# A change to a kernel

A Trainium2 kernel in raw Bass. Each change is traced through the code before it is run; then its result is given, and at the end why.

## The inputs

From the reference program:

~~~python
kernel_name = 'mk_pixart_resid_d1_seqx_r4_b2ca75'
~~~

The reference program's inputs, by name, type and shape:

~~~text
x: float32 [2, 1024, 256]
cond_1024: float32 [2, 256]
ctx_1024: float32 [2, 77, 256]
L0_xcond_attn1_wq: float32 [256, 1024]
L0_xcond_attn1_wk: float32 [256, 1024]
L0_xcond_attn1_wv: float32 [256, 1024]
L0_xcond_attn1_wo: float32 [1024, 256]
L0_xcond_attn1_bo: float32 [256]
L0_xcond_attn2_wq: float32 [256, 1024]
L0_xcond_attn2_wk: float32 [256, 1024]
L0_xcond_attn2_wv: float32 [256, 1024]
L0_xcond_attn2_wo: float32 [1024, 256]
L0_xcond_attn2_bo: float32 [256]
L0_xcond_ff_w1: float32 [256, 2048]
L0_xcond_ff_b1: float32 [2048]
L0_xcond_ff_w2: float32 [1024, 256]
L0_xcond_ff_b2: float32 [256]
L0_xcond_norm1_w: float32 [256, 512]
L0_xcond_norm1_b: float32 [512]
L0_xcond_norm2_w: float32 [256, 512]
L0_xcond_norm2_b: float32 [512]
L0_xcond_norm3_w: float32 [256, 512]
L0_xcond_norm3_b: float32 [512]
L0_ffn_w1: float32 [1024, 256]
L0_ffn_b1: float32 [1024]
L0_ffn_w2: float32 [256, 1024]
L0_ffn_b2: float32 [256]
~~~

## The kernel

This version passes the check below. Parts that the changes do not touch are left out, as marked.

~~~python
from collections import namedtuple
from contextlib import ExitStack
import concourse.bass as bass
from concourse import mybir
ALU = mybir.AluOpType
ACT = mybir.ActivationFunctionType
AX_X = mybir.AxisListType.X
F32 = mybir.dt.float32
F16 = mybir.dt.float16
BF16 = mybir.dt.bfloat16
P = 128
B, S, D = 2, 1024, 256
CTX = 77
H, DH = 16, 64
INNER = H * DH
F = 1024
KC = D // P
TPB = S // P
NT = B * TPB
NP = H // 2
FC = F // P
HALF = 512
TPH = HALF // P
VW = 2 * DH + 1
VP = VW + 1
WS = 64.0
RING = 4
SUM_AT = 5
CREDIT = 2
UNITS = B * NP
CROSS_REST = (True, True, True, True)
# ... lines 32 to 38 stand in the diff
Q_HI, Q_LO, K_HI, K_LO = range(4)
def cross_slots(m):
    return [[(-1, ("out", 0)), (1, m[0][0]), (1, m[0][1])],
            [(-1, ("out", 1)), (1, m[1][0]), (1, m[1][1]), (2, ("q", 0))],
            [(1, ("row", 0)), (1, ("row", 1)), (2, ("q", 1))],
# ... lines 44 to 46 left out
class Attention:
    def __init__(self, ai, name, keys):
        self.ai, self.name, self.keys = ai, name, keys
        self.ks = min(keys, P)
        self.kt = keys // self.ks
        self.kpc = min(self.kt, 2)
        self.groups = self.kt // self.kpc
        self.chunks = 4 * self.groups
        self.k_parts, self.v_tiles, self.max_parts = (2, 4, 2) if self.kt > 1 else (1, 1, 1)
        self.qk_items = 2 + self.k_parts
        self.restacked = ("k", self.k_parts - 1)
# ... lines 58 to 63 stand in the diff
    def chunk(self, c):
        return c // (2 * self.groups), (c // self.groups) % 2, c % self.groups
    def rest_on_pool(self, g, c):
        if self.kt > 1:
# ... lines 68 to 73 left out
class Schedule:
    def __init__(self, AT):
        self.AT, self.steps, self.last = AT, [], {}
        self.turn, self.outer, self.items = 0, 0, [0, 0]
        self.outer_banks = (2,)
    def bank(self, inner):
# ... lines 80 to 84 left out
    def add(self, kind, ai=0, g=0, what=None, c=None, bank=None):
        if kind == "item":
            self.items[ai] += 1
            bank = bank or self.bank(what[0] in ("max", "row"))
        elif kind in ("proj", "normT") and bank is None:
            bank = self.bank(kind == "normT" and len(self.outer_banks) > 1)
        step = Step(kind, ai, g, what, c, bank, self.last.get(bank), self.items[ai])
        if bank is not None:
            self.last[bank] = step
        self.steps.append(step)
        return step
    def proj(self, ai, b, half, t, bank=None):
        return self.add("proj", ai, 8 * b + 4 * half + 3, (b, half, t), None, bank)
    def norm(self, kind, n, bank=None):
        return self.add(kind, 0, n, bank=bank)
    def extras(self, ai, g, c):
        tile = 2 * (g % 4)
        if ai == 0:
# ... lines 103 to 112 left out
            else:
                for t, slots in ((0, (4, 6, 8, 8, 9)), (1, (9, 11, 12, 12, 13))):
                    if c == slots[0]:
                        self.proj(0, 0, 1, tile + t)
# ... lines 117 to 122 stand in the diff
                for v, what in self.boundary.get(c, ()):
                    self.add("item", 1, v, what)
# ... lines 125 to 134 left out
                        self.norm("lo", first + tile - 1)
# ... lines 136 to 138 left out
                    self.norm("norm", first + tile)
# ... lines 140 to 142 left out
                    self.norm("normT", first + tile)
                    self.norm("hi", first + tile)
                    self.norm("norm", first + tile + 1)
                if c == 1:
                    self.norm("lo", first + tile)
                    self.norm("normT", first + tile + 1)
                    self.norm("hi", first + tile + 1)
                if c == 2 and g in (4, 12):
                    self.norm("lo", first + tile + 1)
# ... lines 152 to 154 left out
        ai = a.ai
# ... lines 156 to 175 left out
    def attention(self):
# ... lines 177 to 189 left out
        for i, what in enumerate([("q", 0), ("q", 1), ("k", 0), ("k", 1)]):
# ... lines 191 to 197 left out
        put(slots, 13, 1, m[1][0], ("row", 0), m[1][1])
        for i in (14, 15, 16):
            put(slots, i, 1, *m[1][2 * (i - 13):2 * (i - 12)])
# ... lines 201 to 208 stand in the diff
                         7: [(1, ("q", 1))], 8: [(1, ("k", 0))], 9: [(0, n[0][0])], 10: [(0, n[0][1]), (0, n[1][0])],
                         11: [(0, ("row", 0)), (0, n[1][1])], 12: [(0, ("row", 1)), (0, ("v", 0))]}
        for g in range(UNITS):
            self.unit(a, g, slots if g else first)
        self.add("scores", 1, 0, c=0)
# ... lines 214 to 238 left out
def build(nc, x, cond, ctx_in, w, out):
    AT = [Attention(0, "self", S), Attention(1, "cross", CTX)]
# ... lines 241 to 244 left out
    with es:
        def sb(name, shape, dt):
            return es.enter_context(nc.sbuf_tensor(name, shape, dt))
        def ps(name, shape, dt=F32):
            return es.enter_context(nc.psum_tensor(name, shape, dt))
        def sem(name):
            return es.enter_context(nc.semaphore(name))
        xr = sb("residual", [P, NT, D], F32)
        hT = sb("hT", [P, 2, KC, B * S], F16)
        W = sb("weights", [P, 4, 2, 2048], F16)
        OT = sb("attn_outT", [P, NP, 2, S], F16)
        HB = sb("head_operands", [P, 2, 2, 4, S], F16)
        ST = sb("qk_pairs", [P, 4, S], F16)
        VB = sb("values", [P, 2, TPB, 2, VP], F16)
        E = sb("exps", [P, RING, 1024], F32)
        R = sb("exps_rest", [P, RING, 1024], F16)
        stage = sb("stage", [P, 2, 2048], F32)
# ... lines 262 to 268 left out
        ctxT = sb("ctxT", [P, 2, KC, B, 80], F16)
        identf = sb("identf", [P, P], F32)
        identb = sb("identb", [P, P], BF16)
        ones = sb("ones", [P, P], F32)
        condT = sb("condT", [P, KC, B], F32)
        ncol = sb("norm_cols", [P, 3, 4, B], F32)
        fcol = sb("ff_b1_cols", [P, 16], F32)
        acol = sb("ff_b1_cols_ws", [P, FC], F32)
# ... lines 277 to 284 left out
        nrm = sb("normed", [P, 2, D], F32)
        hf = sb("h_full", [P, 2, KC, P], F32)
        epsc = sb("eps_col", [P, 1], F32)
        mhalf = sb("minus_half", [P, 1], F32)
# ... lines 289 to 294 stand in the diff
        gc = sb("gelu_cols", [P, 9, NT], F32)
        aw = sb("ternary_cols", [P, 2, 8], F32)
        outb = sb("out_tile", [P, 2, D], F32)
        raw = OT[:, :, :, :].rearrange("p a b c -> p (a b c)").bitcast(F32).rearrange("p (i n) -> p i n", i=4)
        nw = E[:, :, :].rearrange("p i (k n) -> p i k n", k=KC)
        emb = R[0:B, :, :].rearrange("b a n -> b (a n)").bitcast(F32)[:, 0:3 * 2 * D].rearrange("b (i n) -> b i n", i=3)
        condr = E[0:B, RING - 1, P:P + D]
        fbr = E[0:16, RING - 1, 0:P]
        nbr = stage[0:B, 0, 0:3 * 512].rearrange("b (i n) -> b i n", i=3)
        cst = stage[0:CTX, 1, 0:B * D].rearrange("s (b d) -> s b d", b=B)
        WU = W[:, 0:2, :, :].rearrange("p a h n -> p (a h n)").rearrange("p (h k n) -> p h k n", h=2, k=KC)
        WD = W[:, 2, :, :].rearrange("p h (f n) -> p h f n", f=FC)
# ... lines 307 to 312 left out
        QT = free_ot[:, 0:KC * B * S].bitcast(BF16).rearrange("p (k n) -> p k n", k=KC)
        U = free_ot[:, KC * B * S:KC * B * S + 2 * TPH * D].bitcast(F32).rearrange("p (t d) -> p t d", t=TPH)
# ... lines 315 to 319 left out
        SP_ = [ps(f"scores{i}", [P, 1024]) for i in range(2)]
        PV_ = [ps(f"outs{i}", [P, 512]) for i in range(2)]
        MM = ps("mixed", [P, 1024])
        M_ = [MM[:, i * 512:(i + 1) * 512] for i in range(2)]
        ITEM = [M_[0], M_[1], PV_[1][:, :], SP_[1][:, HALF:2 * HALF], PV_[0][:, :]]
        def outs(a, c):
# ... lines 326 to 337 stand in the diff
        x_stat, x_var, x_step, x_rs, x_rs2 = sem("x_stat"), sem("x_var"), sem("x_step"), sem("x_rs"), sem("x_rs2")
        ln1_done, nrm_done, biased = sem("ln1_done"), sem("nrm_done"), sem("biased")
        hT_T, hT_hi, hT_full, hT_done = sem("hT_T"), sem("hT_hi"), sem("hT_full"), sem("hT_done")
# ... lines 341 to 387 left out
        def project_no(ai, b, half, t):
            return ((2 * ai + b) * 2 + half) * TPB + t
        def consumed(st):
            if st.kind == "proj":
                return x_new, project_no(st.ai, *st.what) + 1
            if st.kind == "normT":
# ... lines 394 to 400 stand in the diff
                return s.maxed, 2 * a.max_items * st.g + a.max_no(st.what) + 1
            if kind == "row":
                return s.row, CREDIT + 2 * st.g + i + 1
# ... lines 404 to 418 left out
        def at_least(eng, semaphore, n):
            if not (isinstance(n, int) and n <= 0):
                eng.wait_ge(semaphore, n)
        @block.sync
        def _(sp):
# ... lines 424 to 440 stand in the diff
                if ai == 1 and g < 2:
                    sp.wait_ge(AT[0].sem.scores, AT[0].chunks * (UNITS - 1 + g))
                if ai == 1 and g >= 2:
                    sp.wait_ge(s.scores, a.chunks * (g - 1))
                for h in range(2):
                    if ai == 1:
                        sp.wait_ge(s.heads[h], 16 * a.restack_dmas * g + CREDIT)
                    rows, n = slice(h * DH, (h + 1) * DH), a.keys
# ... lines 449 to 459 left out
            def after_split(n):
# ... lines 461 to 465 left out
                elif n == 7:
                    for i in range(2):
                        sp.dma_start(stage[:, i, :], w["ff_w1"][i * P:(i + 1) * P, :]).then_inc(stage_loaded[i], 16)
                elif n == 8:
                    load(stage[:, 0, :], "ff_w2", FC, stage_loaded[0])
                elif n == 9:
                    load(stage[:, 1, :], "ffn_w1", FC, stage_loaded[1])
                elif n == 10:
                    load(stage[:, 0, :], "ffn_w2", KC, stage_loaded[0])
            for a in AT:
                for semaphore in a.sem.heads:
                    sp.sem_inc(semaphore, CREDIT)
# ... lines 478 to 485 stand in the diff
            sp.wait_ge(s.o, CREDIT + 2 * UNITS)
            sp.dma_start(fb1, w["ffn_b1"].partition_broadcast(P)).then_inc(b1_loaded, 16)
            after_split(10)
            o = out.rearrange("b (t p) d -> p (b t) d", p=P)
            for i in range(NT):
                sp.wait_ge(out_ready, i + 1)
                sp.dma_start(o[:, i, :], outb[:, i % 2, :]).then_inc(finished[i % 2], 16)
            for f in finished:
                sp.wait_ge(f, 16 * (NT // 2))
        @block.tensor
# ... lines 496 to 530 stand in the diff
                    pe.wait_ge(s.o, CREDIT + 2 * g + t // TPH + 1)
                if t == 0:
                    pe.wait_ge(split_done, 4 + 4 * ai)
                for n_, (wh, xh) in enumerate(PASSES):
                    for c in range(4 * half, 4 * half + 4):
                        last = mm(ITEM[bank][:, 0:D], OT[:, c, xh, t * P:(t + 1) * P], W[:, 3, wh, c * D:(c + 1) * D],
                                  start=(n_ == 0 and c == 4 * half), stop=(n_ == 2 and c == 4 * half + 3))
                last.then_inc(proj_done, 1)
            def item(ai, g, what, m):
                a, s, kind = AT[ai], AT[ai].sem, what[0]
# ... lines 541 to 547 stand in the diff
                        for c in range(KC):
                            if kind == "q" or ai == 0:
                                o = b * S + what[1] * HALF
                                rhs = hT[:, xh, c, o:o + HALF]
                            else:
                                rhs = ctxT[:, xh, c, b, 0:CTX]
                            last = mm(m[:, 0:rhs.shape[-1]], W[:, 0 if kind == "q" else 1, wh, wc[c]], rhs,
                                      start=(n_ == 0 and c == 0), stop=(n_ == 2 and c == KC - 1))
                elif kind == "v":
                    if g == 0:
                        pe.wait_ge(split_done, 7 if ai else 3)
                    for i in range(a.v_tiles):
                        for n_, (wh, xh) in enumerate(PASSES):
                            for c in range(KC):
                                o = b * S + (what[1] * a.v_tiles + i) * P
                                lhs = hT[:, xh, c, o:o + P] if ai == 0 else ctxT[:, xh, c, b, 0:CTX]
                                last = mm(m[0:a.ks, i * P:(i + 1) * P], lhs, W[:, 2, wh, wc[c]],
                                          start=(n_ == 0 and c == 0), stop=(n_ == 2 and c == KC - 1))
                elif kind == "max":
                    _, h, t, kh = what
# ... lines 568 to 573 stand in the diff
                    else:
                        for i in range(TPH):
                            q = t * TPH + i
                            last = mm(m[:, i * CTX:(i + 1) * CTX], hb[:, QS, q * P:(q + 1) * P], hb[:, KH, 0:CTX],
                                      start=True, stop=True)
                elif kind == "row":
                    pe.wait_ge(s.negmax, CREDIT + 2 * g + what[1] + 1)
                    last = tr(m[0:TPB, 0:P], nm[:, what[1], :], identf[:, :])
                else:
                    pe.wait_ge(s.summed, CREDIT + 4 * g + 3 + what[1])
                    for i in range(TPH):
                        last = tr(m[:, i * P:(i + 1) * P], Osb[:, what[1] * TPH + i, :], identf[:, :])
                last.then_inc(s.item, 1)
            def scores(ai, g, c):
                a, s, par = AT[ai], AT[ai].sem, g % 2
                h, half, gr = a.chunk(c)
                before = a.chunks * g + c - 1
                if ai == 1 and before < 1:
# ... lines 592 to 597 stand in the diff
                    pe.wait_ge(s.rows[h], 16 * (g + 1) + CREDIT)
                hb = HB[:, par, h, :, half * HALF:(half + 1) * HALF]
                for j in range(a.kpc):
                    k0 = (gr * a.kpc + j) * P
                    kb = HB[:, par, h, :, k0:k0 + a.ks]
                    o = SP_[c % 2][0:a.ks, j * HALF:(j + 1) * HALF]
                    mm(o, kb[:, KH, :], hb[:, QS, :], start=True, stop=False)
                    last = mm(o, kb[:, KL, :], hb[:, QM, :], start=False, stop=True)
                last.then_inc(s.scores, 1)
            def values(ai, g, c):
                a, s, par = AT[ai], AT[ai].sem, g % 2
# ... lines 609 to 619 left out
                for q in range(TPH):
                    o = outs(a, c)[:, q * (DH + 1):(q + 1) * (DH + 1)]
                    for j in range(a.kpc):
                        kt = gr * a.kpc + j
# ... lines 624 to 627 left out
                        last = mm(o, R[0:a.ks, slot, sl], vb[:, DH:VW], start=False, stop=(kt == a.kt - 1),
                                  skip_group_check=True)
                last.then_inc(s.exp_slots, 1)
            def piece(st):
                if st.after:
                    pe.wait_ge(*consumed(st.after))
                if st.kind == "item":
                    item(st.ai, st.g, st.what, ITEM[st.bank])
                elif st.kind == "proj":
                    project(st.ai, *st.what, st.g, st.bank)
                elif st.kind == "normT":
                    norm_T(st.g, st.bank)
                elif st.kind == "scores":
# ... lines 641 to 648 stand in the diff
            pe.wait_ge(AT[1].sem.exps, CREDIT + AT[1].chunks * UNITS)
            pe.wait_ge(AT[1].sem.summed, CREDIT + 4 * UNITS)
            pe.wait_ge(hT_done, 2 * NT + TPB)
            pe.wait_ge(split_done, 10)
            def up(tc, f):
                at_least(pe, z_full, tc * FC + f - 1)
                for half in range(2):
                    for n_, (wh, xh) in enumerate(PASSES):
                        for k in range(KC):
                            last = mm(SP_[f % 2][:, half * HALF:(half + 1) * HALF],
# ... lines 659 to 662 left out
            def down(tc, t):
# ... lines 664 to 669 left out
                for n_, (wh, xh) in enumerate(PASSES):
                    for f in range(FC):
                        last = mm(PV_[t % 2][:, 0:D], zT[:, f, xh, t * P:(t + 1) * P], WD[:, wh, f, :],
                                  start=(n_ == 0 and f == 0), stop=(n_ == 2 and f == FC - 1))
                last.then_inc(down_done, 1)
            MB = [m.bitcast(BF16) for m in M_]
# ... lines 676 to 796 left out
            mm2(14, (out_ready, 13))
            mm2(15, (out_ready, 14))
# ... lines 799 to 825 stand in the diff
            def h_hi(n):
# ... lines 827 to 839 stand in the diff
                    return
                act.wait_ge(s.item, n_item)
# ... lines 842 to 865 left out
                else:
                    batch, hp = 2 * ai + g // NP, g % NP
# ... lines 868 to 870 left out
            def exps(ai, g, c):
# ... lines 872 to 878 left out
                A(E[0:a.ks, c % RING, 0:n], SP_[c % 2][0:a.ks, 0:n], ACT.Exp, scale=SCALE).then_inc(s.exps, 1)
            def piece(st):
                if st.kind == "item":
                    item(st.ai, st.g, st.what, ITEM[st.bank], st.no)
                elif st.kind == "scores":
                    exps(st.ai, st.g, st.c)
                elif st.kind == "split":
                    split_hi_part(st.c)
                elif st.kind == "norm1":
# ... lines 888 to 893 stand in the diff
                    act.sem_inc(semaphore, CREDIT)
            for st in STEPS:
                piece(st)
            def front_u(g):
                t0, n = FRONT[g]
                act.wait_ge(f_ready, g + 1)
                if g == 0:
                    act.wait_ge(proj_done, 8 * TPB)
# ... lines 902 to 1046 left out
        def _(pool):
            G = nc.gpsimd
# ... lines 1049 to 1053 left out
            G.memset(minus[:, :], -1.0).then_inc(zeroed, 1)
            G.memset(identf[:, :], 0.0).then_inc(cleared, 1)
            G.memset(identb[:, :], 0.0).then_inc(cleared, 1)
            pool.wait_ge(cleared, 2)
            for m in (identf, identb):
                G.affine_select(out=m[:, :], in_=m[:, :], compare_op=ALU.not_equal, fill=1.0, base=0,
                                pattern=[[-1, P]], channel_multiplier=1).then_inc(consts, 1)
            pool.wait_ge(consts, 2)
            for par in range(2):
# ... lines 1063 to 1084 stand in the diff
                G.tensor_tensor(xtmp[:, 0, c], xmv[:, c, 1], ec, ALU.add).then_inc(x_step, 1)
                pool.wait_ge(x_step, 4 * g + 1)
                G.tensor_tensor(xrs[:, 0, c], xtmp[:, 0, c], mh, ALU.pow).then_inc(x_rs, 1)
                pool.wait_ge(x_rs, g + 1)
                G.tensor_tensor(xtmp[:, 1, c], xmv[:, c, 1], xrs[:, 0, c], ALU.mult).then_inc(x_step, 1)
                pool.wait_ge(x_step, 4 * g + 2)
                G.tensor_tensor(xtmp[:, 0, c], xtmp[:, 1, c], xrs[:, 0, c], ALU.mult).then_inc(x_step, 1)
                pool.wait_ge(x_step, 4 * g + 3)
                G.tensor_tensor(xtmp[:, 1, c], xtmp[:, 0, c], ec, ALU.add).then_inc(x_step, 1)
                pool.wait_ge(x_step, 4 * g + 4)
                G.tensor_tensor(xrs[:, 1, c], xtmp[:, 1, c], mh, ALU.pow).then_inc(x_rs2, 1)
            def add_bias_rows(n):
                t = n % NT
                pool.wait_ge(nrm_done, n + 1)
                G.tensor_tensor(xr[:, t, :], xr[:, t, :], bias[:, n // NT, :], ALU.add).then_inc(biased, 1)
            def h_lo(n):
                t = n % NT
# ... lines 1102 to 1110 stand in the diff
                    pool.wait_ge(s.exps, CREDIT + a.chunks * g + c + 1)
                    e, n = E[0:a.ks, c % RING, 0:a.kpc * HALF], a.kpc * HALF
                    G.tensor_tensor(R[0:a.ks, c % RING, 0:n], e,
                                    e.bitcast(BF16).rearrange("p (n two) -> p n two", two=2)[:, :, 1],
                                    ALU.subtract).then_inc(s.rest_p, 1)
            def piece(st):
                if st.kind == "rest":
                    rest(st.ai, st.g, st.c)
# ... lines 1119 to 1128 stand in the diff
                pool.wait_ge(biased, 2 * NT + t + 1)
                G.tensor_tensor(xr[:, t, :], xr[:, t, :], xs[:, t, :], ALU.add).then_inc(x_added, 1)
            pool.wait_ge(x_again, 16)
            for t in range(TPB):
# ... lines 1133 to 1183 left out
        def _(dve):
            V = nc.vector
            dve.wait_ge(consts, 2)
            def split(n):
                lo, src = split_parts(n, 1)[:2]
                hi = split_parts(n, 0)[0]
                dve.wait_ge(split_hi, n + 1)
                V.scalar_tensor_tensor(out=lo, in0=src, scalar=WS, in1=hi, op0=ALU.mult, op1=ALU.subtract).then_inc(split_done, 1)
            def statistics(n, src):
                par = n % 2
# ... lines 1194 to 1199 left out
                V.bn_aggr(out=mv[:, par, :], in_=stats[:, par, :]).then_inc(var_done, 1)
            def norm_x(i):
                dve.wait_ge(x_rs, i // 4 + 1)
                for t in range(i, i + 4):
                    V.tensor_scalar(xr[:, t, :], xr[:, t, :], xmv[:, t, 0:1], xrs[:, 0, t:t + 1],
                                    ALU.subtract, ALU.mult).then_inc(ln1_done, 1)
            def normalise(n):
                par = n % 2
                dve.wait_ge(hT_T, n - 1)
# ... lines 1209 to 1216 stand in the diff
                for t in range(n):
                    V.bn_stats(out=xst[:, t, :], in_=xr[:, i + t, :]).then_inc(x_stat, 1)
# ... lines 1219 to 1248 stand in the diff
                    dve.wait_ge(hT_done, n - 1)
                dve.wait_ge(hT_T, n + 1)
# ... lines 1251 to 1270 stand in the diff
                    V.scalar_tensor_tensor(out=at(a, g, 1)[:, sl], in0=m[:, 0:wid], scalar=1 / WS, in1=at(a, g, 0)[:, sl],
                                           op0=ALU.mult, op1=ALU.subtract).then_inc(s.qk, 1)
                elif kind == "v":
# ... lines 1274 to 1277 left out
                    V.scalar_tensor_tensor(out=vb[:, :, 0:DH], in0=src, scalar=1 / WS, in1=vb[:, :, DH:2 * DH],
                                           op0=ALU.mult, op1=ALU.subtract).then_inc(s.v, 1)
# ... lines 1280 to 1330 left out
            def piece(st):
# ... lines 1332 to 1337 left out
                elif st.kind == "split":
                    split(st.c)
                elif st.kind == "proj":
                    projected(st.ai, *st.what, ITEM[st.bank])
                elif st.kind == "norm":
# ... lines 1343 to 1348 stand in the diff
            for st in STEPS:
                piece(st)
            def z_low(tc, f):
                dve.wait_ge(z_hi, tc * FC + f + 1)
                V.scalar_tensor_tensor(out=zT[:, f, 1, :], in0=E[:, 2 + f % 2, 0:HALF], scalar=1 / WS,
                                       in1=zT[:, f, 0, :], op0=ALU.mult, op1=ALU.subtract).then_inc(z_lo, 1)
# ... lines 1355 to 1589 left out
~~~

## The check

Each version is built for the chip and then run in the instruction-level simulator with its race detector on. The run must end, and the outputs must be finite and agree with the reference within bounds. A version can fail by a data race, a semaphore race, a deadlock, NaN or inf, wrong values, a read of memory that it has not written, or a refusal by the build. The simulator fills memory that was never written with NaN and refuses most reads of bytes that still belong to an earlier tile.

## Change 1, to the kernel above

~~~diff
--- before.py
+++ after.py
@@ -32,7 +32,7 @@
 CROSS_SPLITS = {(4, 0): 7, (14, 0): 8, (14, 2): 9}
 LATE_OUT = True
 EPS = 1e-5
-SMALL = 13
+SMALL = 10
 MAGIC = 1.5 * 2.0 ** 23
 SCALE = DH ** -0.5
 QS, QM, KH, KL = range(4)
@@ -58,6 +58,12 @@
         self.restack_dmas = 3 if self.kt > 1 else 4
         self.v_items = self.kt // self.v_tiles
         self.max_items = 2 * TPH * 2 if self.kt > 1 else 2
+    def qk_no(self, g, what):
+        kind, i = what
+        order = [("q", 0), ("q", 1), ("k", 0), ("k", 1)]
+        if g == 0 and self.kt > 1:
+            order = [("q", 0), ("k", 0), ("q", 1), ("k", 1)]
+        return self.qk_items * g + order.index(what)
     def max_no(self, what):
         _, h, t, kh = what
         return h * self.max_items + (t * 2 + kh if self.kt > 1 else t)
@@ -117,6 +123,8 @@
                     for kind, slot in zip(("norm", "normT", "hi", "lo"), slots[1:]):
                         if c == slot:
                             self.norm(kind, NT + tile + t)
+            if (g, c) == (1, 8):
+                self.add("split", c=3)
             if (g, c) in ((14, 8), (14, 11), (15, 1)):
                 self.add("split", c={8: 4, 11: 5, 1: 6}[c])
             if late:
@@ -201,8 +209,33 @@
         put(slots, 14, 0, ("out", 0))
         put(slots, 16, 0, ("out", 1))
         first = [f + s[n:] for f, s, n in zip(first, slots, own)]
-        for what in [("q", 0), ("q", 1), ("k", 0), ("k", 1), ("v", 0)] + m[0][:8] + [("v", 1)] + m[0][8:] + [("row", 0)]:
+        def first_item(kind, i, bank):
+            self.add("item", 0, 0, (kind, i), bank=bank)
+        for t in range(TPB + 1):
+            if t < TPB:
+                self.add("norm1", 0, t)
+            if t:
+                self.norm("normT", t - 1, t % 2)
+                self.norm("hi", t - 1)
+                self.norm("lo", t - 1)
+            if t == 4:
+                self.add("split", c=1)
+            if t == 6:
+                first_item("q", 0, 2)
+            if t == 7:
+                first_item("k", 0, 4)
+        first_item("q", 1, 2)
+        first_item("k", 1, 4)
+        self.add("setup", what="tokens")
+        self.add("setup", what="embed")
+        self.add("split", c=2)
+        for i, what in enumerate(m[0]):
+            if i in (6, 12):
+                first_item("v", i // 12, (2, 4)[i // 12])
             self.add("item", 0, 0, what)
+        self.add("setup", what="rows")
+        self.add("item", 0, 0, ("row", 0))
+        self.add("setup", what="columns")
         self.add("scores", 0, 0, c=0)
         n = [[("max", h, t, 0) for t in range(2)] for h in range(2)]
         self.boundary = {2: [(0, ("q", 0))], 3: [(0, ("q", 1))], 4: [(0, ("k", 0))], 6: [(1, ("q", 0))],
@@ -289,6 +322,7 @@
         unmagic = sb("minus_magic", [P, 1], F32)
         magic = sb("magic", [P, 1], F32)
         minus = sb("minus_one", [P, 1], F32)
+        warmed = sb("warmed", [P, 1], F32)
         fst = sb("front_stats", [P, NT, 6], F32)
         fmv = sb("front_mean_var", [P, NT, 2], F32)
         fc = sb("front_cols", [P, 14, NT], F32)
@@ -326,12 +360,13 @@
             return SP_[0][:, HALF:2 * HALF] if a.kt == 1 and c % 2 else PV_[0][:, :]
         x_loaded = [sem(f"x_loaded{i}") for i in range(4)]
         w_loaded = [sem(f"w_loaded{i}") for i in range(4)]
-        small_loaded = sem("small_loaded")
+        cond_loaded, norm1_loaded, small_loaded = sem("cond_loaded"), sem("norm1_loaded"), sem("small_loaded")
         stage_loaded = [sem(f"stage_loaded{i}") for i in range(2)]
-        zeroed, cleared = sem("zeroed"), sem("cleared")
+        zeroed, cleared, warm = sem("zeroed"), sem("cleared"), sem("warm")
         consts = sem("consts")
         cond_T, cond_cols = sem("cond_T"), sem("cond_cols")
-        emb_mm, emb_rows, emb_T, cols_ready = sem("emb_mm"), sem("emb_rows"), sem("emb_T"), sem("cols_ready")
+        emb_mm, emb_add, emb_rows, emb_T, cols_ready = (
+            sem("emb_mm"), sem("emb_add"), sem("emb_rows"), sem("emb_T"), sem("cols_ready"))
         ctx_T, ctx_hi, ctx_ready = sem("ctx_T"), sem("ctx_hi"), sem("ctx_ready")
         split_hi, split_done = sem("split_hi"), sem("split_done")
         stat_done, var_done, eps_done, rstd_done = sem("stat_done"), sem("var_done"), sem("eps_done"), sem("rstd_done")
@@ -394,7 +429,7 @@
                 return hT_full, 2 * (st.g + 1)
             a, s, kind, i = AT[st.ai], AT[st.ai].sem, st.what[0], st.what[1]
             if kind in ("q", "k"):
-                return s.qk, a.qk_items * st.g + i + (3 if kind == "k" else 1)
+                return s.qk, a.qk_no(st.g, st.what) + 1
             if kind == "v":
                 return s.v, a.v_items * st.g + i + 1
             if kind == "max":
@@ -424,17 +459,17 @@
             def load(dst, name, rows, semaphore):
                 sp.dma_start(dst.rearrange("p (k n) -> p k n", k=rows),
                              w[name].rearrange("(k p) n -> p k n", p=P)).then_inc(semaphore, 16)
-            for i in range(4):
+            def load_x(i):
                 t = NT // 4
                 sp.dma_start(xr[:, t * i:t * i + t, :],
                              x.rearrange("b (t p) d -> p (b t) d", p=P)[:, t * i:t * i + t, :]).then_inc(x_loaded[i], 16)
+            load_x(0)
+            load_x(1)
             for i, n in enumerate(("attn1_wq", "attn1_wk", "attn1_wv")):
                 load(raw[:, i, :], n, KC, w_loaded[i])
+            load_x(2)
+            load_x(3)
             load(raw[:, 3, :], "attn1_wo", FC, w_loaded[3])
-            sp.wait_ge(ctx_T, 1)
-            sp.wait_ge(emb_rows, 3)
-            load(stage[:, 0, :], "attn2_wq", KC, stage_loaded[0])
-            load(stage[:, 1, :], "attn2_wk", KC, stage_loaded[1])
             def restack(ai, g):
                 a, s, par = AT[ai], AT[ai].sem, g % 2
                 sp.wait_ge(s.qk, a.qk_items * (g + 1))
@@ -478,8 +513,13 @@
             for st in STEPS:
                 if st.kind == "item" and st.what == AT[st.ai].restacked:
                     restack(st.ai, st.g)
-                elif st.kind == "split":
+                elif st.kind == "split" and st.c > 3:
                     after_split(st.c)
+                elif st.kind == "setup" and st.what == "columns":
+                    sp.wait_ge(ctx_T, 1)
+                    sp.wait_ge(emb_rows, 4)
+                    load(stage[:, 0, :], "attn2_wq", KC, stage_loaded[0])
+                    load(stage[:, 1, :], "attn2_wk", KC, stage_loaded[1])
             s = AT[1].sem
             sp.wait_ge(s.scores, AT[1].chunks * (UNITS - 1))
             sp.dma_start(xs, x.rearrange("b (t p) d -> p (b t) d", p=P)).then_inc(x_again, 16)
@@ -496,35 +536,45 @@
         def _(pe):
             mm, tr = nc.tensor.matmul, nc.tensor.transpose
             pe.wait_ge(consts, 2)
-            pe.wait_ge(small_loaded, 16 * SMALL)
+            pe.wait_ge(cond_loaded, 16)
             for k in range(KC):
                 last = tr(M_[0][:, k * B:(k + 1) * B], condr[:, k * P:(k + 1) * P], identf[0:B, 0:B])
             last.then_inc(cond_T, 1)
+            embedded = (SP_[1][0:B, 0:512], SP_[0][0:B, 0:512], SP_[0][0:B, 512:1024])
+            def embed(i):
+                for k in range(KC):
+                    last = mm(embedded[i], condT[:, k, :], nw[:, i, k, :], start=(k == 0), stop=(k == KC - 1))
+                last.then_inc(emb_mm, 1)
+            def columns(i, m):
+                for c in range(4):
+                    last = tr(m[:, i * 8 + c * 2:i * 8 + c * 2 + 2], emb[:, i, c * P:(c + 1) * P], identf[0:B, 0:B])
+                return last
             pe.wait_ge(cond_cols, 1)
-            for i, o in enumerate((SP_[0][0:B, 0:512], SP_[0][0:B, 512:1024], SP_[1][0:B, 0:512])):
-                for k in range(KC):
-                    mm(o, condT[:, k, :], nw[:, i, k, :], start=(k == 0), stop=(k == KC - 1)).then_inc(emb_mm, 1)
-            pe.wait_ge(emb_rows, 4)
-            for i in range(3):
-                for c in range(4):
-                    tr(M_[0][:, i * 8 + c * 2:i * 8 + c * 2 + 2], emb[:, i, c * P:(c + 1) * P], identf[0:B, 0:B])
-            tr(M_[0][:, 32:48], fbr[:, :], identf[0:16, 0:16]).then_inc(emb_T, 1)
-            for b in range(B):
-                for k in range(KC):
-                    last = tr(M_[1][:, (b * KC + k) * CTX:(b * KC + k + 1) * CTX], cst[:, b, k * P:(k + 1) * P],
-                              identf[0:CTX, 0:CTX])
-            last.then_inc(ctx_T, 1)
-            pe.wait_ge(cols_ready, 4)
-            pe.wait_ge(ctx_ready, 1)
+            pe.wait_ge(norm1_loaded, 32)
+            embed(0)
+            pe.wait_ge(emb_rows, 2)
+            columns(0, M_[1]).then_inc(emb_T, 1)
+            pe.wait_ge(cols_ready, 1)
+            def setup(what):
+                if what == "embed":
+                    pe.wait_ge(small_loaded, 16 * SMALL)
+                    embed(1)
+                    embed(2)
+                elif what == "columns":
+                    pe.wait_ge(emb_rows, 4)
+                    columns(1, SP_[1])
+                    columns(2, SP_[1])
+                    tr(SP_[1][:, 32:48], fbr[:, :], identf[0:16, 0:16]).then_inc(emb_T, 1)
+                    for b in range(B):
+                        for k in range(KC):
+                            o = HALF + (b * KC + k) * CTX
+                            last = tr(SP_[1][:, o:o + CTX], cst[:, b, k * P:(k + 1) * P], identf[0:CTX, 0:CTX])
+                    last.then_inc(ctx_T, 1)
             def norm_T(n, bank):
                 pe.wait_ge(nrm_done, n + 1)
                 for k in range(KC):
                     last = tr(ITEM[bank][:, k * P:(k + 1) * P], nrm[:, n % 2, k * P:(k + 1) * P], identf[:, :])
                 last.then_inc(hT_T, 1)
-            for n in range(TPB):
-                if n >= 2:
-                    pe.wait_ge(hT_full, 2 * (n - 1))
-                norm_T(n, n % 2)
             def project(ai, b, half, t, g, bank):
                 s = AT[ai].sem
                 if t % TPH < 2:
@@ -541,7 +591,10 @@
                 b, hp, par = g // NP, g % NP, g % 2
                 wc = [slice(hp * P + c * INNER, hp * P + c * INNER + P) for c in range(KC)]
                 if kind in ("q", "k"):
-                    if what == ("q", 0) and hp == 0:
+                    if (ai, g) == (0, 0):
+                        pe.wait_ge(hT_done, TPH * (what[1] + 1))
+                        pe.wait_ge(split_done, 1 if kind == "q" else 2)
+                    elif what == ("q", 0) and hp == 0:
                         pe.wait_ge(hT_done, NT * ai + TPB * (b + 1))
                         pe.wait_ge(split_done, 6 if ai else 2)
                     for n_, (wh, xh) in enumerate(PASSES):
@@ -568,6 +621,8 @@
                     hb = HB[:, par, h, :, :]
                     if (t, kh) == (0, 0):
                         pe.wait_ge(s.heads[h], 16 * a.restack_dmas * (g + 1) + CREDIT)
+                        if (ai, g) == (0, 0):
+                            pe.wait_ge(cleared, 16)
                     if ai == 0:
                         last = mm(m[:, :], hb[:, QS, t * P:(t + 1) * P], hb[:, KH, kh * HALF:(kh + 1) * HALF],
                                   start=True, stop=True)
@@ -592,6 +647,11 @@
                     pe.wait_ge(AT[0].sem.exps, CREDIT + AT[0].chunks * UNITS + before)
                 elif before > 0:
                     pe.wait_ge(s.exps, CREDIT + before)
+                elif before == 0:
+                    pe.wait_ge(cols_ready, 4)
+                    pe.wait_ge(ctx_ready, 2)
+                else:
+                    pe.wait_ge(emb_rows, 4)
                 if ai == 1 and c % 2 == 0:
                     pe.wait_ge(s.summed, CREDIT + 4 * g + c - 2 if g or c else CREDIT)
                 if c % (2 * a.groups) == 0:
@@ -641,8 +701,8 @@
                     scores(st.ai, st.g, st.c)
                 elif st.kind == "values":
                     values(st.ai, st.g, st.c)
-            pe.wait_ge(cleared, 16)
-            pe.wait_ge(hT_full, 2 * TPB)
+                elif st.kind == "setup":
+                    setup(st.what)
             for st in STEPS:
                 piece(st)
             pe.wait_ge(*consumed(schedule.last[3]))
@@ -799,27 +859,33 @@
         @block.scalar
         def _(act):
             A = nc.scalar.activation
-            for i, n in enumerate(("norm1_w", "norm2_w", "norm3_w")):
-                act.dma_start(nw[:, i, :, :], w[n].rearrange("(k p) n -> p k n", p=P)).then_inc(small_loaded, 16)
-            act.dma_start(condr, cond).then_inc(small_loaded, 16)
-            for i, n in enumerate(("norm1_b", "norm2_b", "norm3_b")):
-                act.dma_start(nbr[:, i, :], w[n].partition_broadcast(B)).then_inc(small_loaded, 16)
+            def load_norm(i, semaphore):
+                act.dma_start(nw[:, i, :, :], w[f"norm{i + 1}_w"].rearrange("(k p) n -> p k n", p=P)).then_inc(semaphore, 16)
+                act.dma_start(nbr[:, i, :], w[f"norm{i + 1}_b"].partition_broadcast(B)).then_inc(semaphore, 16)
+            act.dma_start(condr, cond).then_inc(cond_loaded, 16)
+            load_norm(0, norm1_loaded)
+            act.wait_ge(zeroed, 1)
+            A(warmed[:, :], epsc[:, :], ACT.Copy).then_inc(warm, 1)
+            act.wait_ge(x_loaded[1], 16)
+            load_norm(1, small_loaded)
+            load_norm(2, small_loaded)
             act.dma_start(cst, ctx_in.rearrange("b s d -> s b d")).then_inc(small_loaded, 16)
             act.dma_start(fbr[:, :], w["ff_b1"].rearrange("(c p) -> c p", p=P)).then_inc(small_loaded, 16)
             for i, n in enumerate(("attn1_bo", "attn2_bo", "ff_b2", "ffn_b2")):
                 act.dma_start(bias[:, i, :], w[n].partition_broadcast(P)).then_inc(small_loaded, 16)
-            act.wait_ge(consts, 2)
             def split_hi_part(n):
                 dst, src, loaded, count = split_parts(n, 0)
                 act.wait_ge(loaded, count)
                 A(dst, src, ACT.Copy, scale=WS).then_inc(split_hi, 1)
-            for i in range(4):
-                split_hi_part(i)
-            act.wait_ge(ctx_T, 1)
-            A(ctxT[:, 0, :, :, 0:CTX], M_[1][:, 0:B * KC * CTX].rearrange("p (b k n) -> p k b n", b=B, k=KC),
-              ACT.Copy).then_inc(ctx_hi, 1)
-            act.wait_ge(cols_ready, 4)
+            def setup(what):
+                if what == "columns":
+                    act.wait_ge(ctx_T, 1)
+                    A(ctxT[:, 0, :, :, 0:CTX], SP_[1][:, HALF:HALF + B * KC * CTX].rearrange("p (b k n) -> p k b n", b=B, k=KC),
+                      ACT.Copy).then_inc(ctx_hi, 1)
+            split_hi_part(0)
             def first_norm(n):
+                act.wait_ge(ln1_done, n + 1)
+                act.wait_ge(x_rs2, n // 4 + 1)
                 if n >= 2:
                     act.wait_ge(hT_T, n - 1)
                 A(nrm[:, n % 2, :], xr[:, n, :], ACT.Copy, scale=xrs[:, 1, n:n + 1]).then_inc(nrm_done, 1)
@@ -827,13 +893,6 @@
                 t = n % NT
                 act.wait_ge(hT_full, 2 * n + 2)
                 A(hT[:, 0, :, t * P:(t + 1) * P], hf[:, n % 2, :, :], ACT.Copy).then_inc(hT_hi, 1)
-            act.wait_ge(ln1_done, NT)
-            act.wait_ge(x_rs2, NT // 4)
-            for n in range(TPB + 2):
-                if n < TPB:
-                    first_norm(n)
-                if n >= 2:
-                    h_hi(n - 2)
             def item(ai, g, what, m, n_item):
                 a, s, kind, par = AT[ai], AT[ai].sem, what[0], g % 2
                 if kind == "max":
@@ -888,6 +947,8 @@
                     first_norm(st.g)
                 elif st.kind == "hi":
                     h_hi(st.g)
+                elif st.kind == "setup":
+                    setup(st.what)
             for a in AT:
                 act.sem_inc(a.sem.exp_slots, RING)
                 for semaphore in [a.sem.row, a.sem.exps] + a.sem.rows:
@@ -1063,22 +1124,23 @@
                 for h in range(2):
                     for part in (QM, KL):
                         G.memset(HB[DH:P, par, h, part, :].bitcast(F32), 0.0).then_inc(cleared, 1)
-            pool.wait_ge(cleared, 10)
-            for par in range(2):
-                for h in range(2):
-                    G.memset(HB[DH:DH + 1, par, h, KL, :], 1.0).then_inc(cleared, 1)
-            pool.wait_ge(cleared, 14)
-            for par in range(2):
-                G.memset(VB[:, par, :, :, 2 * DH:VW], 1.0).then_inc(cleared, 1)
+            def ones_rows():
+                pool.wait_ge(cleared, 10)
+                for par in range(2):
+                    for h in range(2):
+                        G.memset(HB[DH:DH + 1, par, h, KL, :], 1.0).then_inc(cleared, 1)
+                pool.wait_ge(cleared, 14)
+                for par in range(2):
+                    G.memset(VB[:, par, :, :, 2 * DH:VW], 1.0).then_inc(cleared, 1)
             def rstd(n, par, ready):
                 pool.wait_ge(ready, n + 1)
                 G.tensor_tensor(ve[:, par:par + 1], mv[:, par, 1:2], epsc[:, :], ALU.add).then_inc(eps_done, 1)
                 pool.wait_ge(eps_done, n + 1)
                 G.tensor_tensor(rs[:, par:par + 1], ve[:, par:par + 1], mhalf[:, :], ALU.pow).then_inc(rstd_done, 1)
             pool.wait_ge(zeroed, 2)
-            n = 4
-            for i in range(0, NT, n):
-                g = i // n
+            def token_rstd(g):
+                n = 4
+                i = n * g
                 c = slice(i, i + n)
                 ec, mh = epsc[:, :].to_broadcast([P, n]), mhalf[:, :].to_broadcast([P, n])
                 pool.wait_ge(x_var, i + n)
@@ -1102,9 +1164,19 @@
                 pool.wait_ge(hT_hi, n + 1)
                 G.tensor_tensor(hT[:, 1, :, t * P:(t + 1) * P], hf[:, n % 2, :, :], hT[:, 0, :, t * P:(t + 1) * P],
                                 ALU.subtract).then_inc(hT_done, 1)
-            pool.wait_ge(small_loaded, 16 * SMALL)
-            for n in range(TPB):
-                add_bias_rows(n)
+            def setup(what):
+                if what == "tokens":
+                    pool.wait_ge(hT_done, TPB)
+                    ones_rows()
+                    pool.wait_ge(cleared, 16)
+                    for g in (2, 3):
+                        token_rstd(g)
+                    pool.wait_ge(small_loaded, 16 * SMALL)
+                    for n in range(TPB):
+                        add_bias_rows(n)
+            pool.wait_ge(cleared, 10)
+            for g in (0, 1):
+                token_rstd(g)
             def rest(ai, g, c):
                 a, s = AT[ai], AT[ai].sem
                 if a.rest_on_pool(g, c):
@@ -1119,10 +1191,12 @@
                 elif st.kind == "proj" and st.what[1] == 1:
                     n = (2 * st.ai + st.what[0]) * TPB + st.what[2]
                     rstd(n, n % 2, var_done)
-                elif st.kind in ("norm", "norm1"):
+                elif st.kind in ("norm", "norm1") and st.g >= TPB:
                     add_bias_rows(st.g)
                 elif st.kind == "lo":
                     h_lo(st.g)
+                elif st.kind == "setup":
+                    setup(st.what)
             for st in STEPS:
                 piece(st)
             def add_x(t):
@@ -1209,8 +1283,8 @@
                 dve.wait_ge(rstd_done, n - NT + 1)
                 V.tensor_scalar(nrm[:, par, :], xr[:, n % NT, :], mv[:, par, 0:1], rs[:, par:par + 1],
                                 ALU.subtract, ALU.mult).then_inc(nrm_done, 1)
-            n = 4
-            for i in range(0, NT, n):
+            def token_stats(i):
+                n = 4
                 dve.wait_ge(x_loaded[i // n], 16)
                 if i:
                     dve.wait_ge(x_var, i)
@@ -1219,30 +1293,44 @@
                 dve.wait_ge(x_stat, i + n)
                 for t in range(n):
                     V.bn_aggr(out=xmv[:, i + t, :], in_=xst[:, t, :]).then_inc(x_var, 1)
-                if i:
-                    norm_x(i - n)
-            norm_x(NT - n)
+            embedded = (SP_[1][0:B, 0:512], SP_[0][0:B, 0:512], SP_[0][0:B, 512:1024])
+            def embedding(i, n):
+                dve.wait_ge(emb_mm, i + n)
+                for j in range(i, i + n):
+                    V.tensor_tensor(emb[:, j, :], embedded[j], nbr[:, j, :], ALU.add).then_inc(emb_add, 1)
+                dve.wait_ge(emb_add, i + n)
+                V.tensor_scalar(emb[:, i:i + n, 0:D], emb[:, i:i + n, 0:D], 1.0, None, ALU.add).then_inc(emb_rows, 2)
+            def columns(i, n, m):
+                V.tensor_copy(ncol[:, i:i + n, :, :].rearrange("p i c b -> p (i c b)"), m[:, 8 * i:8 * (i + n)]).then_inc(cols_ready, 1)
+            def setup(what):
+                if what == "tokens":
+                    token_stats(8)
+                    token_stats(12)
+                elif what == "rows":
+                    for i in (8, 12):
+                        norm_x(i)
+                    embedding(1, 2)
+                elif what == "columns":
+                    dve.wait_ge(emb_T, 2)
+                    columns(1, 2, SP_[1])
+                    V.tensor_copy(fcol[:, :], SP_[1][:, 32:48]).then_inc(cols_ready, 1)
+                    V.tensor_scalar(acol[:, :], SP_[1][:, 32:32 + FC], WS, None, ALU.mult).then_inc(cols_ready, 1)
+                    dve.wait_ge(ctx_hi, 1)
+                    for b in range(B):
+                        o = HALF + b * KC * CTX
+                        V.tensor_tensor(ctxT[:, 1, :, b, 0:CTX],
+                                        SP_[1][:, o:o + KC * CTX].rearrange("p (k n) -> p k n", k=KC),
+                                        ctxT[:, 0, :, b, 0:CTX], ALU.subtract).then_inc(ctx_ready, 1)
             dve.wait_ge(cond_T, 1)
             V.tensor_copy(condT[:, :, :], M_[0][:, 0:KC * B].rearrange("p (k b) -> p k b", k=KC)).then_inc(cond_cols, 1)
-            for i in range(2):
-                split(i)
-            dve.wait_ge(emb_mm, 2 * 3)
-            for i, o in enumerate((SP_[0][0:B, 0:512], SP_[0][0:B, 512:1024], SP_[1][0:B, 0:512])):
-                V.tensor_tensor(emb[:, i, :], o, nbr[:, i, :], ALU.add).then_inc(emb_rows, 1)
-            dve.wait_ge(emb_rows, 3)
-            V.tensor_scalar(emb[:, :, 0:D], emb[:, :, 0:D], 1.0, None, ALU.add).then_inc(emb_rows, 1)
-            split(2)
+            token_stats(0)
+            token_stats(4)
+            norm_x(0)
+            embedding(0, 1)
             dve.wait_ge(emb_T, 1)
-            V.tensor_copy(ncol[:, :, :, :].rearrange("p i c b -> p (i c b)"), M_[0][:, 0:24]).then_inc(cols_ready, 1)
-            V.tensor_copy(fcol[:, :], M_[0][:, 32:48]).then_inc(cols_ready, 1)
-            V.tensor_scalar(acol[:, :], M_[0][:, 32:32 + FC], WS, None, ALU.mult).then_inc(cols_ready, 1)
-            dve.wait_ge(ctx_hi, 1)
-            V.tensor_tensor(ctxT[:, 1, :, 0, 0:CTX], M_[1][:, 0:KC * CTX].rearrange("p (k n) -> p k n", k=KC),
-                            ctxT[:, 0, :, 0, 0:CTX], ALU.subtract).then_inc(cols_ready, 1)
-            V.tensor_tensor(ctxT[:, 1, :, 1, 0:CTX], M_[1][:, KC * CTX:2 * KC * CTX].rearrange("p (k n) -> p k n", k=KC),
-                            ctxT[:, 0, :, 1, 0:CTX], ALU.subtract).then_inc(ctx_ready, 1)
-            split(3)
-            dve.wait_ge(ln1_done, NT)
+            columns(0, 1, M_[1])
+            split(0)
+            norm_x(4)
             def h_full(n, m):
                 par, norm, b = n % 2, n // NT, n % NT // TPB
                 if n >= 2:
@@ -1251,20 +1339,10 @@
                 for k in range(KC):
                     V.tensor_scalar(hf[:, par, k, :], m[:, k * P:(k + 1) * P], ncol[:, norm, k, b:b + 1],
                                     ncol[:, norm, 2 + k, b:b + 1], ALU.mult, ALU.add).then_inc(hT_full, 1)
-            def first_lo(n):
-                dve.wait_ge(hT_hi, n + 1)
-                V.tensor_tensor(hT[:, 1, :, n * P:(n + 1) * P], hf[:, n % 2, :, :], hT[:, 0, :, n * P:(n + 1) * P],
-                                ALU.subtract).then_inc(hT_done, 1)
-            for n in range(TPB + 1):
-                if n < TPB:
-                    h_full(n, M_[n % 2])
-                if n:
-                    first_lo(n - 1)
             def item(ai, g, what, m, n_item):
                 a, s, kind, par = AT[ai], AT[ai].sem, what[0], g % 2
                 if kind in ("q", "k"):
-                    j = what[1] + (2 if kind == "k" else 0)
-                    dve.wait_ge(s.qk_hi, a.qk_items * g + j + 1)
+                    dve.wait_ge(s.qk_hi, a.qk_no(g, what) + 1)
                     wid = HALF if kind == "q" or ai == 0 else CTX
                     at = queries if kind == "q" else keys
                     sl = slice(what[1] * HALF, what[1] * HALF + wid)
@@ -1343,6 +1421,8 @@
                     normalise(st.g)
                 elif st.kind == "normT":
                     h_full(st.g, ITEM[st.bank])
+                elif st.kind == "setup":
+                    setup(st.what)
             for a in AT:
                 for semaphore in (a.sem.o, a.sem.summed, a.sem.negmax):
                     dve.sem_inc(semaphore, CREDIT)
~~~

### Trace

1. The hunks in order.
   - `SMALL` goes from 13 to 10.
   - `qk_no` gives q0, k0, q1, k1 for self unit 0.
   - Split 3 moves to (1, 8).
   - The schedule's start becomes steps norm1/normT/hi/lo, splits 1 and 2, items in banks 2 and 4, and four `setup` kinds.
   - A `warmed` column is added, plus semaphores `cond_loaded`, `norm1_loaded`, `warm`, `emb_add`.
   - `consumed` uses `qk_no`.
   - SP reorders its loads and defers the stage reloads to "columns".
   - PE embeds norm 0 early, and norms 1 and 2 through SP_[0] and SP_[1]. Its waits on `cleared`, `hT_full`, `cols_ready`, `ctx_ready` move.
   - ACT splits its loads and loses the `consts` wait.
   - Pool defers the ones rows, token groups 2 and 3 and the bias rows, and takes over all `lo` work.
   - DVE splits its statistics, embedding and columns.

2. Load counts. `cond_loaded` gets one DMA (16). `norm1_loaded` gets nw0 and nbr0 (32), and PE waits 32. `small_loaded` gets two `load_norm` calls (4), cst, fbr and four biases: 10. All three waits ask for the full total, the only value that the Trainium skill (DMA: Bandwidth & Descriptors) lets stand for landed data.

3. Does every reader of loaded bytes sit behind a wait? condr is read by PE after `cond_loaded`. nbr0 is read by DVE after `emb_mm` 1, and PE raised that only after `norm1_loaded` 32. nbr1 and nbr2 are read after `emb_mm` 3, behind `small_loaded` 160 in `setup("embed")`. cst and fbr are read by PE after that same wait. Biases are read by Pool after its own wait.

4. `emb_mm`: one per `embed`, so 1, 2, 3; `embedding(0,1)` waits 1 and `embedding(1,2)` waits 3. `emb_add` goes 1, then 3, matching `i + n`. `emb_rows` goes to 2, then 4, and PE and SP wait 2 and 4. The form `.then_inc(emb_rows, 2)` is unusual: the Trainium skill (overview) says that compute semaphores increment by 1. Would the build refuse it? No printed builder line refuses a larger amount, and the count agrees with every wait, but this stays a residual risk.

5. Early PSUM. M_[0] holds the cond transposes; DVE copies them and PE waits `cond_cols` 1 before anything else. `embed(0)` fills SP_[1] bank 0; DVE reads it, then raises `emb_rows` to 2. `columns(0, M_[1])` is read by DVE's copy, and PE waits `cols_ready` 1 before the steps. normT 0 and 1 thus meet empty banks. From n = 2, `st.after` is the step two earlier, so normT 2 waits `hT_full` 2; normT 7 waits 12 for normT 5. First max items in banks 0 and 1 wait 14 and 16.

6. ncol row 0 is written by DVE and read later by DVE as a pointer scalar in `h_full`. Is it ordered? `h_full` waits `hT_T` n+1, and PE raises that only after waiting `cols_ready` 1, so the copy has completed.

7. Steps t = 0..8 across engines. t = 0: ACT norm1(0), waiting `ln1_done` 1 and `x_rs2` 1. t = 1: norm1(1), normT(0), hi(0), lo(0). t = 2: ACT waits `hT_T` 1, given at t = 1. At t = 6, q0 waits `hT_done` 4 while lo(5) is already scheduled. t = 7: k0 waits `split_done` 2, from the split at t = 4. t = 8: lo(7), then q1 and k1 wait 8. `ln1_done` 8 needs `x_rs` 2, which Pool gives in its prologue from `x_var` 8; DVE's prologue gives that. No cycle.

8. `lo` moves from DVE to Pool. hf has two slots; `h_full(n)` waits `hT_done` n-1, which Pool now raises after reading the slot. Operands lie in SBUF, so the ban on Pool touching PSUM is respected.

9. Item numbers. Actual order in unit 0: q0, k0, q1, k1. `qk_no` gives 0, 1, 2, 3. Bank 2: q0, then q1 waiting `s.qk` 1, then v0 waiting 3. Bank 4: k0, then k1 waiting 2, then v1 waiting 4. In later self units q0, q1, k0, k1 give 0..3; cross k gives index 2, the same as before. Restack follows ("k",1) and waits 4.

10. Bank 4 is PV_[0], which `outs` uses. Could the first values overwrite v1 unread? The opening lines of `values` are left out. But v1 comes before max items 12..15 in DVE's queue, and the row item waits `negmax`; scores wait on the rows made from it. DVE's lo of v1 also reads ACT's hi copy, as printed by `in1=vb[:, :, DH:2 * DH]`. So v1 is drained.

11. `setup` "tokens". Pool waits its own `hT_done` 8, runs `ones_rows` (cleared to 14, then 16), then `token_rstd(2)` and `(3)`, needing `x_var` 12 and 16 from DVE's "tokens". DVE waits only `x_loaded[2]` and `[3]`. `add_bias_rows(0..7)` waits `nrm_done` up to 8, already given; rows 8 up are skipped only for `st.g < TPB`, so each row is biased once.

12. The removed `cleared` 16 wait. HB is first read by max items; (t, kh) = (0, 0) now waits 16 in unit 0. Restack may run beside `ones_rows`. The zero fills precede it, since any `hT_done` follows Pool's `cleared` 10. The ones row is partition 64 of KL; the restack lines are partly left out, but the zero fill of `HB[DH:P` in QM and KL marks that half as not theirs. VB's column 2*DH lies beside, not in, the v writes at 0:2*DH.

13. "embed", "rows", "columns". SP_[0] banks receive embeds 1 and 2; scores c = 0 (before = -1) waits `emb_rows` 4. "columns" writes SP_[1] bank 0 at 8:24 and 32:48 after `emb_rows` 4, and bank 1 with ctx. Scores c = 1 waits `cols_ready` 4 (1 + 1 + 1 + 1) and `ctx_ready` 2 (loop of two). While PE writes ctx, DVE reads the other bank; ACT reads ctx after `ctx_T`, and DVE after `ctx_hi`. No two engines meet in one bank. `bank()` is left out, so whether bank 3 serves unit 0 is not seen; the self scores own that bank, which argues against it.

14. Aliases. nw is E slots 0..2, fbr and condr slot 3, emb 6144 bytes of R. The first exp follows scores c = 0, which PE issues after embeds and all transposes. nbr and cst in stage are reloaded only after `ctx_T` 1 and `emb_rows` 4. raw[:, 3] is OT pairs 6 and 7; split 3 at unit 1 precedes outputs of pair 6. `project` still waits `split_done` 4, and c = 8 exists only in the 16-chunk unit, so split 3 comes once.

15. ACT's dropped `consts` wait. ACT's new early read is epsc, after `zeroed` 1. Which memset comes first is in left-out lines; Pool's own wait of 2 before epsc and mhalf shows both among the first two. `warmed` feeds nothing. Minor doubt.

16. Weighing: no certain fault. The riskiest access is columns and ctx sharing SP_[1] with self scores; `pe.wait_ge(cols_ready, 4)` and `pe.wait_ge(ctx_ready, 2)` close it. Remaining doubts are the increment of 2, epsc's order and the unseen `values` waits. The forecast is a pass.

Verdict before the run: it passes the check (chance of passing: 81 in 100).

### Result

The version passed the check.

## Why change 1 passed

A near version failed with a data race:

~~~text
RaceCondition: Single-core race (core 0)
READ(minus_half) without proper synchronization with prior op WRITE(minus_half) which is Activation instruction #4, but this READ is only synchronized with Activation instructions through #0.
Prior Instruction I-15512 : ACT Activation wait:S[zeroed]>=2 out=[dt.float32@minus_half_set:[[1, 128], [1, 1]]] in=[dt.float32@minus_half_set:[[1, 128], [1, 1]], 0, 1, 0] func=ActivationFunctionType.Copy  update:S[warm]++1
[cut]
~~~

From that version to this one:

~~~diff
--- before.py
+++ after.py
@@ -323,4 +323,5 @@
         magic = sb("magic", [P, 1], F32)
         minus = sb("minus_one", [P, 1], F32)
+        warmed = sb("warmed", [P, 1], F32)
         fst = sb("front_stats", [P, NT, 6], F32)
         fmv = sb("front_mean_var", [P, NT, 2], F32)
@@ -864,6 +865,6 @@
             act.dma_start(condr, cond).then_inc(cond_loaded, 16)
             load_norm(0, norm1_loaded)
-            act.wait_ge(zeroed, 2)
-            A(mhalf[:, :], mhalf[:, :], ACT.Copy).then_inc(warm, 1)
+            act.wait_ge(zeroed, 1)
+            A(warmed[:, :], epsc[:, :], ACT.Copy).then_inc(warm, 1)
             act.wait_ge(x_loaded[1], 16)
             load_norm(1, small_loaded)
@@ -1129,4 +1130,5 @@
                     for h in range(2):
                         G.memset(HB[DH:DH + 1, par, h, KL, :], 1.0).then_inc(cleared, 1)
+                pool.wait_ge(cleared, 14)
                 for par in range(2):
                     G.memset(VB[:, par, :, :, 2 * DH:VW], 1.0).then_inc(cleared, 1)
@@ -1165,5 +1167,7 @@
             def setup(what):
                 if what == "tokens":
+                    pool.wait_ge(hT_done, TPB)
                     ones_rows()
+                    pool.wait_ge(cleared, 16)
                     for g in (2, 3):
                         token_rstd(g)
~~~

The change adds an early ACT activation beside Pool's constants. In this version it is `A(warmed[:, :], epsc[:, :], ACT.Copy).then_inc(warm, 1)`: it writes a column that no printed line reads, and only reads `epsc`, behind `act.wait_ge(zeroed, 1)`. Pool also only reads `epsc` later, and these two reads of an SBUF column need no order.

The near version instead ran `A(mhalf[:, :], mhalf[:, :], ACT.Copy)`, writing a constant that Pool uses as the exponent of `ALU.pow`. Its message names that write (ACT, `update:S[warm]++1`) and a read of `minus_half` that is synchronized with Activation only through #0, while the write is #4. The message does not name the reader; it is likely the `mh` operand in `token_rstd`. Pool waits there for `zeroed`, `x_var` and its own steps, and no printed line waits on `warm`. Copying the column onto itself keeps its value, but the checker counts it as a write.

The rule, from the message: a read must be ordered after a prior write by another engine. The overview page says likewise that engines are ordered only by semaphores. The new `warmed` column removes the pair. The three Pool waits that the diff also adds are on semaphores that Pool itself raises, and they do not touch `minus_half`.

The remaining printed moves hold, for example `pe.wait_ge(cols_ready, 4)` (1+1+1+1) and `pe.wait_ge(ctx_ready, 2)` before scores reuse SP_[1]. The chip was not run.

The trace in hindsight. The forecast was right. Step 13 carried the verdict; step 15 touched the near fault's place with "`warmed` feeds nothing" but did not ask what a write to a shared constant would do.

Step 1, "norms 1 and 2 through SP_[0] and SP_[1]", is loose: both embeds write SP_[0], as step 13 says, and only their columns use SP_[1].

Step 5, "banks 0 and 1 wait 14 and 16", is false: `self.norm("normT", t - 1, t % 2)` puts normT 7 in bank 0 and normT 6 in bank 1, so 16 and 14.

Step 11, "DVE waits only `x_loaded[2]` and `[3]`", is false: `token_stats` also waits `x_var` and `x_stat`. Its "rows 8 up are skipped only for `st.g < TPB`" is muddled: the steps below `TPB` are skipped, and `st.g >= TPB` adds rows 8 up, so its conclusion that each row is biased once stands.

Steps 10, 12, 13 and 15 rested partly on left-out lines. The pass settles, for the checker, the increment of 2, the `epsc` read and the unseen `values` waits.

To carry over. When an early warm-up activation is added to one engine, check that its output is a column no other instruction reads or writes, or that every other access to it is ordered against it, for example a later read by a wait on its semaphore, even if the value written is unchanged.
